# A change to a kernel

A Trainium2 kernel in Tile. Each change is traced through the code before it is run; then its result is given, and at the end why.

## The inputs

From the reference program:

~~~python
kernel_name = 'mk_flamingo_gated_d4_seqx_r4_a2a067'
~~~

The reference program's inputs, by name, type and shape:

~~~text
x: float32 [16, 128, 256]
ctx_1024: float32 [16, 128, 256]
fside_Bx1xSxS2_0: float32 [16, 1, 128, 128]
mask_BxSxS2_bk0: bool [16, 128, 128]
mask_BxS2_bk0: bool [16, 128]
g_xattn: float32 [4]
g_ffn: float32 [4]
L0_xattn_Wq: float32 [256, 256]
L0_xattn_bq: float32 [256]
L0_xattn_Wk: float32 [256, 256]
L0_xattn_bk: float32 [256]
L0_xattn_Wv: float32 [256, 256]
L0_xattn_bv: float32 [256]
L0_xattn_Wo: float32 [256, 256]
L0_xattn_bo: float32 [256]
L0_ffn_router_w: float32 [8, 256]
L0_ffn_gate_w: float32 [8, 704, 256]
L0_ffn_up_w: float32 [8, 704, 256]
L0_ffn_down_w: float32 [8, 256, 704]
L1_xattn_Wq: float32 [256, 256]
L1_xattn_bq: float32 [256]
L1_xattn_Wk: float32 [256, 256]
L1_xattn_bk: float32 [256]
L1_xattn_Wv: float32 [256, 256]
L1_xattn_bv: float32 [256]
L1_xattn_Wout: float32 [256, 256]
L1_xattn_bout: float32 [256]
L1_ffn_gate_w: float32 [8, 256]
L1_ffn_gate_bias: float32 [8]
L1_ffn_w1: float32 [8, 512, 256]
L1_ffn_w2: float32 [8, 256, 512]
L1_ffn_w3: float32 [8, 512, 256]
L1_ffn_sw1: float32 [512, 256]
L1_ffn_sw2: float32 [256, 512]
L1_ffn_sw3: float32 [512, 256]
L2_xattn_Wq: float32 [256, 256]
L2_xattn_bq: float32 [256]
L2_xattn_Wk: float32 [256, 256]
L2_xattn_bk: float32 [256]
L2_xattn_Wv: float32 [256, 256]
L2_xattn_bv: float32 [256]
L2_xattn_Wo: float32 [256, 256]
L2_xattn_bo: float32 [256]
L2_ffn_phi_w: float32 [2048, 256]
L2_ffn_phi_b: float32 [2048]
L2_ffn_expert_w: float32 [64, 256, 256]
L2_ffn_expert_b: float32 [64, 256]
L3_xattn_W_Q: float32 [256, 1024]
L3_xattn_W_K: float32 [256, 1024]
L3_xattn_W_V: float32 [256, 1024]
L3_xattn_W_O: float32 [1024, 256]
L3_ffn_Wq: float32 [256, 512]
L3_ffn_bq: float32 [512]
L3_ffn_bn_gamma: float32 [64]
L3_ffn_bn_beta: float32 [64]
L3_ffn_sub_key0: float32 [32, 32]
L3_ffn_sub_key1: float32 [32, 32]
L3_ffn_expert_down: float32 [256, 256]
L3_ffn_expert_up: float32 [256, 256]
~~~

## The kernel

This version passes the check below. Parts that the changes do not touch are left out, as marked.

~~~python
from contextlib import ExitStack
import numpy as np
import concourse.bacc as bacc
import concourse.bass as bass
import concourse.tile as tile
from concourse import mybir
from concourse._compat import with_exitstack
from concourse.bass_utils import run_bass_kernel_spmd
from concourse.masks import make_identity
F32 = mybir.dt.float32
I32 = mybir.dt.int32
BF16 = mybir.dt.bfloat16
AF = mybir.ActivationFunctionType
ALU = mybir.AluOpType
AX = mybir.AxisListType
P = 128
B, S, D = 16, 128, 256
NH = 16
NG, GT = 4, 512
# ... lines 20 to 22 left out
WSLOT = 4352
NBLK0 = B * S // P + 7
NBLK1 = 2 * B * S // P + 7
@with_exitstack
def flamingo_gated(ctx: ExitStack, tc: tile.TileContext, a, out):
# ... lines 28 to 34 stand in the diff
    psum = ctx.enter_context(tc.tile_pool(name="psum", bufs=8, space=bass.MemoryType.PSUM))
    def bank(name):
# ... lines 37 to 47 stand in the diff
    nc.scalar.activation(gates, gates, AF.Tanh)
    def gate_x(layer):
        return gates[:, layer : layer + 1]
    def gate_f(layer):
        return gates[:, 4 + layer : 5 + layer]
    ident = const.tile([P, P], F32, name="ident")
    make_identity(nc, ident)
# ... lines 55 to 58 left out
    before = const.tile([P, P], F32, name="before")
# ... lines 60 to 70 left out
    tiles = counting(2 * B, P, "tiles")
    parti = const.tile([P, 1], I32, name="parti")
    nc.gpsimd.iota(parti, pattern=[[0, 1]], base=0, channel_multiplier=1)
    part = const.tile([P, 1], F32, name="part")
# ... lines 75 to 77 left out
    parity = const.tile([P, 2], F32, name="parity")
# ... lines 79 to 88 left out
    results = [tc.dram_tile([(2 * B + n) * S, D], F32, name=f"results{i}") for i, n in enumerate((NBLK0, NBLK1))]
    def load_slot(src, cols, name, queue=nc.sync):
        t = wp.tile([P, WSLOT], F32, tag="w", name=name)
        queue.dma_start(out=t[:, 0:cols], in_=src)
# ... lines 93 to 106 stand in the diff
    ctxT = {}
    def load_context(g):
        t = ctxp.tile([P, 2, GT], F32, tag="ctxT", name="ctxT")
# ... lines 110 to 115 stand in the diff
        nc.gpsimd.tensor_scalar(ve, src, eps, 1.0, ALU.add, ALU.mult)
        nc.gpsimd.tensor_tensor(dst, ve, nhalf.to_broadcast([P, n]), ALU.pow)
    def mean_rstd(src, eps=1e-5):
        st = small.tile([P, 6], F32, tag="st", name="st")
        nc.vector.bn_stats(out=st, in_=src)
        mv = small.tile([P, 2], F32, tag="mv", name="mv")
# ... lines 122 to 133 left out
    def layernorm_T(b, dst, keep=None):
        xn = keep
        if xn is None:
            xn = row.tile([P, D], F32, tag="xn", name="xn")
        layernorm(b, xn)
        transposed(xn, dst)
    def add_gated(b, ps, gate):
        nc.vector.scalar_tensor_tensor(xb[b], ps, gate, xb[b], ALU.mult, ALU.add)
    def pipeline(n, *stages):
        for t in range(n + len(stages) - 1):
# ... lines 144 to 296 stand in the diff
                nc.gpsimd.memset(v[:, :, :, 16:32], 0.0)
                vbuf.append(v)
            kTs, qTs, xnTs, probs, outs = {}, {}, {}, {}, {}
            def keys(b):
                g = b // G
                at = b * S % GT
                if at == 0:
                    load_context((b * S // GT + 1) % NG)
                cT = ctxT[b * S // GT][:, :, at : at + gt]
                kT = gp.tile([P, 2, 2, gt], F32, tag="kT", name="kT")
                pk = bank("pk")
# ... lines 308 to 313 left out
                for c in range(2):
                    for i in range(2):
                        nc.scalar.activation(
                            kT[:, c, i, :], pk[:, c * gt : (c + 1) * gt], AF.Identity,
                            bias=bk[:, i, c : c + 1], scale=parity[:, i : i + 1],
# ... lines 319 to 333 left out
            def queries(g):
                qT = gp.tile([P, 2, gt], F32, tag="qT", name="qT")
                pq = bank("pq")
                for c in range(2):
                    for k in range(2):
                        nc.tensor.matmul(
                            pq[:, c * gt : (c + 1) * gt], lhsT=wq[:, k, c * P : (c + 1) * P], rhs=xnTs[g][:, k, :],
                            start=(k == 0), stop=(k == 1),
                        )
                for c in range(2):
                    nc.scalar.activation(
# ... lines 345 to 354 stand in the diff
                if half == 0:
                    probs[b] = [None] * 4
                slot = (2 * half, 2 * half + 1)
                banks = {j: bank(f"sc{j}") for j in slot}
                for c in range(2):
                    for j in slot:
                        r = slice(32 * j, 32 * (j + 1))
# ... lines 362 to 365 left out
                for j in slot:
                    sc = banks[j].rearrange("p (c k) -> p c k", c=4)
                    e = ap.tile([P, 4, S], F32, tag="e", name="e", bufs=8)
                    if bias is not None:
                        nc.vector.tensor_tensor(e, sc, added[b][0].unsqueeze(1).to_broadcast([P, 4, S]), ALU.add)
                        sc = e
                    mx = small.tile([P, 4], F32, tag="mx", name="mx")
# ... lines 373 to 376 left out
            def normalise(b):
                for e in probs[b]:
                    rec = small.tile([P, 4], F32, tag="rec", name="rec")
                    nc.vector.tensor_reduce(rec, e, AX.X, ALU.add)
                    nc.vector.reciprocal(rec, rec)
                    if bias is not None:
                        nc.vector.tensor_scalar(rec, rec, added[b][1], None, ALU.mult)
                    nc.gpsimd.tensor_tensor(e, e, rec.unsqueeze(2).to_broadcast([P, 4, S]), ALU.mult)
            def turn(b, half):
                for j in (2 * half, 2 * half + 1):
                    e = probs[b][j]
                    pe = bank("pe")
                    for c in range(4):
                        nc.tensor.transpose(pe[:, c * P : (c + 1) * P], e[:, c, :], ident)
                    eT = ap.tile([P, 4, S], F32, tag="eT", name="eT", bufs=6)
                    nc.scalar.copy(eT, pe.rearrange("p (c q) -> p c q", c=4))
                    probs[b][j] = eT
# ... lines 394 to 405 left out
                oT = ap.tile([P, 2, S], F32, tag="oT", name="oT")
                nc.scalar.copy(oT, av[:, 0:256].rearrange("p (c t) -> p c t", c=2))
                outs[b] = oT
            def output(b):
                oT = outs.pop(b)
                po = bank("po")
                for k in range(2):
                    nc.tensor.matmul(po[:, 0:D], lhsT=oT[:, k, :], rhs=wo[:, k, :], start=(k == 0), stop=(k == 1))
                add_gated(b, po[:, 0:D], gate_x(layer))
                nc.gpsimd.tensor_tensor(xb[b], xb[b], tgbo, ALU.add)
# ... lines 416 to 439 left out
        xnT = {}
        def norm(b):
            g, i = divmod(b, 4)
            if i == 0:
                xnT[g] = xtp.tile([P, 2, GT], F32, tag="xnT", name="xnT")
            layernorm_T(b, xnT[g][:, :, i * S : (i + 1) * S], keep[b] if keep is not None else None)
# ... lines 446 to 453 left out
    class Routing:
# ... lines 455 to 479 left out
        def fill(self, pool, nblk, cum):
# ... lines 481 to 512 left out
            at = pool.tile([P, n, B], F32, name="at")
# ... lines 514 to 547 left out
            tok = pool.tile([P, nblk], I32, name="tok")
# ... lines 549 to 556 left out
            nc.vector.tensor_tensor(
                past, end[:, 8:16].unsqueeze(1).to_broadcast([P, nblk, 8]),
                count[:, 0:nblk].unsqueeze(2).to_broadcast([P, nblk, 8]), ALU.is_le,
            )
            expert = pool.tile([P, nblk], F32, name="expert")
            nc.vector.tensor_reduce(expert, past, AX.X, ALU.add)
# ... lines 563 to 569 stand in the diff
        table = src.rearrange("e p c -> (e p) c")
        cuts = [(i0, min(256, inter - i0)) for i0 in range(0, inter, 256)]
        with ExitStack() as es:
            mp = es.enter_context(tc.tile_pool(name=f"moe{layer}", bufs=2))
            weights, tokens, hidden, hiddenT = {}, {}, {}, {}
            def fetch(out, of, rows, j):
                nc.gpsimd.indirect_dma_start(
                    out=out, out_offset=None, in_=of,
                    in_offset=bass.IndirectOffsetOnAxis(ap=rows[:, j : j + 1], axis=0),
                )
# ... lines 580 to 582 left out
                xr = mp.tile([P, D], F32, tag="xr", name="xr", bufs=3)
# ... lines 584 to 589 left out
            def gate_up(j, cut):
                i0, m = cut
                wgu = weights[j][:, 0 : 4 * inter].rearrange("p (g c i) -> p c g i", g=2, c=2)
# ... lines 593 to 600 left out
                sg = mp.tile([P, 256], F32, tag="sg", name="sg", bufs=3)
# ... lines 602 to 605 left out
                hT = mp.tile([P, nic, P], F32, tag="hT", name="hT")
# ... lines 607 to 619 left out
            def down(j):
                wd = weights.pop(j)[:, 4 * inter : width].rearrange("p (c d) -> p c d", c=nic)
                hT = hiddenT.pop(j)
                pd = bank("pd")
# ... lines 624 to 629 left out
                nc.vector.tensor_copy(y, pd[:, 0:D])
                i = nc.gpsimd.indirect_dma_start(
                    out=results[layer], in_=y, in_offset=None,
                    out_offset=bass.IndirectOffsetOnAxis(ap=routing.target[:, j : j + 1], axis=0),
                )
                tc.declare_no_dep(i.ins, group=f"results{layer}", reason="each row of results is written once")
                tc.add_to_no_dep_group(f"results{layer}", i.ins)
# ... lines 637 to 642 stand in the diff
                    turn_hidden(t - 1)
                if 0 <= t + 1 < nblk:
                    turn_tokens(t + 1)
                if 0 <= t < nblk:
                    for cut in cuts[1:]:
# ... lines 648 to 666 stand in the diff
            for e in range(n_exp):
                t = load_slot(src[e], 4 * inter + nic * D, f"we{layer}_{e}")
                wg = t[:, 0 : 2 * inter].rearrange("p (c i) -> p c i", c=2)
                wu = t[:, 2 * inter : 4 * inter].rearrange("p (c i) -> p c i", c=2)
                wd = t[:, 4 * inter : 4 * inter + nic * D].rearrange("p (c d) -> p c d", c=nic)
                for g in range(NG):
                    hT = mp.tile([P, nic, GT], F32, tag="hT", name="hT")
                    for ic in range(nic):
                        m = min(P, inter - ic * P)
                        cols = slice(ic * P, ic * P + m)
                        pg = bank("pg")
                        pu = bank("pu")
                        for k in range(2):
                            nc.tensor.matmul(pg[0:m, :], lhsT=wg[:, k, cols], rhs=xnT[g][:, k, :], start=(k == 0), stop=(k == 1))
                        for k in range(2):
                            nc.tensor.matmul(pu[0:m, :], lhsT=wu[:, k, cols], rhs=xnT[g][:, k, :], start=(k == 0), stop=(k == 1))
                        sg = mp.tile([P, GT], F32, tag="sg", name="sg", bufs=3)
                        nc.scalar.activation(sg[0:m, :], pg[0:m, :], AF.Silu)
                        nc.vector.tensor_tensor(hT[0:m, ic, :], sg[0:m, :], pu[0:m, :], ALU.mult)
                    for i in range(4):
                        b = 4 * g + i
                        pd = bank("pd")
                        for ic in range(nic):
                            m = min(P, inter - ic * P)
                            nc.tensor.matmul(
                                pd[:, 0:D], lhsT=hT[0:m, ic, i * S : (i + 1) * S], rhs=wd[0:m, ic, :],
                                start=(ic == 0), stop=(ic == nic - 1),
                            )
                        add_gated(b, pd[:, 0:D], weight(b, e))
    def attention_ffn0():
        with tc.tile_pool(name="r0", bufs=1) as rp:
            wr = rp.tile([P, 2, 8], F32, name="wr0")
            nc.sync.dma_start(out=wr, in_=a["rw0"])
            routing = Routing(0, rp, 1, NBLK0, wr)
            vals = [rp.tile([P, 16], F32, tag=f"lg{i}", name=f"lg{i}") for i in range(2)]
            for t in vals:
                nc.gpsimd.memset(t, SENT)
            def route(b):
                xn = row.tile([P, D], F32, tag="xn", name="xn")
                xT = rp.tile([P, 2, P], F32, tag="rT", name="rT", bufs=2)
                layernorm_T(b, xT, xn)
                nc.sync.dma_start(out=normed[0][b * S : (b + 1) * S, :], in_=xn)
                nc.vector.tensor_copy(vals[b % 2][:, 0:8], routing.logits(b, xT))
                routing.choose(b, vals[b % 2])
# ... lines 711 to 718 stand in the diff
            gb = rp.tile([P, 8], F32, name="gb1")
            nc.sync.dma_start(out=gb, in_=broadcast(a["gb1"], 8))
            routing = Routing(1, rp, 2, NBLK1, wr)
# ... lines 722 to 728 stand in the diff
                if i == 0:
                    xnT[g] = xtp.tile([P, 2, GT], F32, tag="xnT", name="xnT")
                xn = row.tile([P, D], F32, tag="xn", name="xn")
                xT = xnT[g][:, :, i * S : (i + 1) * S]
                layernorm_T(b, xT, xn)
# ... lines 734 to 742 left out
                nc.vector.reciprocal(tot, tot)
                nc.vector.tensor_scalar(lg, lg, tot, None, ALU.mult)
                nc.vector.tensor_tensor(vals[b % 2][:, 0:8], lg, gb, ALU.add)
                routing.choose(b, vals[b % 2])
                nc.vector.tensor_scalar(lg, lg, gate_f(1), None, ALU.mult)
                for t, m in zip(weights, routing.masks):
# ... lines 749 to 766 stand in the diff
            phi = load_slot(a["phi"], 4096, "phi")[:, 0:4096].rearrange("p (c n) -> p c n", c=2)
            yt = [yp.tile([P, 2, D], F32, tag=f"yt{c}", name=f"yt{c}") for c in range(8)]
            top = yp.tile([P, B, 2, 32], F32, name="top")
            xtT, ews, ebs, xs, xsT = {}, {}, {}, {}, {}
            def load_experts(n):
                ews[n] = load_slot(a["ew2"][n], 4096, f"ew{n}")[:, 0:4096].rearrange("p (e c d) -> p e c d", e=8, c=2)
# ... lines 773 to 826 left out
            def fetch(n):
                cw = wp.tile([P, WSLOT], F32, tag="w", name="cw")[:, 0:4096].rearrange("p (i m) -> p i m", i=2)
                nc.sync.dma_start(out=cw, in_=spill[2 * n : 2 * n + 2].rearrange("i p m -> p i m"))
                for i in range(2):
                    cws[2 * n + i] = cw[:, i, :]
# ... lines 832 to 886 left out
            with tc.tile_pool(name="comb", bufs=3) as cp:
# ... lines 888 to 901 left out
                def turn(u):
                    b, q = divmod(u, 4)
                    pt = bank("pt")
                    for c in range(4):
                        nc.tensor.transpose(
                            pt[:, c * P : (c + 1) * P], cws[b][:, (4 * q + c) * P : (4 * q + c + 1) * P], ident
                        )
                    cTs[u] = cp.tile([P, 4, S], F32, tag="cT", name="cT", bufs=5)
                    nc.scalar.copy(cTs[u], pt.rearrange("p (c t) -> p c t", c=4))
# ... lines 911 to 936 left out
    def attention_ffn3():
        norm, xnT = norm_stage()
        attention3(after=[norm])
        with ExitStack() as es:
            kp = es.enter_context(tc.tile_pool(name="pk", bufs=1))
            pp = es.enter_context(tc.tile_pool(name="pw", bufs=2))
# ... lines 943 to 961 left out
            half = kp.tile([P, 1], F32, name="half")
            nc.gpsimd.memset(half, 0.5)
            def inv_norm(dst, sumsq, n):
                nc.gpsimd.tensor_tensor(dst, sumsq, half.to_broadcast([P, n]), ALU.pow)
                nc.vector.tensor_scalar(dst, dst, 1e-12, None, ALU.max)
                nc.vector.reciprocal(dst, dst)
# ... lines 968 to 1005 left out
                t = kp.tile([P, D], F32, tag=f"eh{b}", name="eh")
# ... lines 1007 to 1032 left out
            def score(b):
                q = qT[b // 4][:, :, (b % 4) * S : (b % 4 + 1) * S]
                both = ctxp.tile([P, 2, 4, S], F32, tag="ctxT", name="both")
                q2, qn = both[:, 0], both[:, 1]
                nc.scalar.activation(q2, q, AF.Square, bias=shift, scale=gain)
                nc.scalar.activation(qn, q, AF.Identity, bias=shift, scale=gain)
                pn = bank("pn")
                for c in range(4):
# ... lines 1041 to 1047 stand in the diff
                sc = scored[b % 3]
                nc.scalar.copy(sc[:, :, 0:32], ps.rearrange("p (g k) -> p g k", k=32))
# ... lines 1050 to 1056 stand in the diff
                for h in range(16):
                    nc.vector.max(out=best[:, h, :], in_=sc[:, h, :])
                nc.vector.memset(best[:, :, 4:8], SENT)
                rep = pp.tile([P, 16, 36], F32, tag="rep", name="rep", bufs=1)
# ... lines 1061 to 1068 left out
                wv = w.rearrange("p (h s) k -> p h s k", s=2)
# ... lines 1070 to 1077 left out
                rest = pp.tile([P, 1], F32, tag="rest", name="rest", bufs=3)
# ... lines 1079 to 1084 left out
                picked[b] = pr, rest
            def mix(b):
                pr, rest = picked.pop(b)
                we = bank("we")
                for h in range(8):
# ... lines 1090 to 1100 stand in the diff
                transposed(mixed.pop(b), eT)
                po = bank("po")
                for k in range(2):
                    nc.tensor.matmul(po[:, 0:D], lhsT=eT[:, k, :], rhs=wu[:, k, :], start=(k == 0), stop=(k == 1))
                add_gated(b, po[:, 0:D], gate_f(3))
                nc.sync.dma_start(out=out[b], in_=xb[b])
            for t in range(B + 4):
                if 2 <= t < B + 2:
                    pick(t - 2)
                if t < B:
                    score(t)
                if 3 <= t < B + 3:
# ... lines 1113 to 1119 stand in the diff
                m = rp.tile([P, S], a["mask"].dtype, tag="m", name="m")
                nc.sync.dma_start(out=m, in_=a["mask"][b])
                r = rp.tile([P, S], F32, tag="r", name="r")
                nc.sync.dma_start(out=r, in_=a["rel"][b])
                mf = rp.tile([P, S], F32, tag="mf", name="mf")
                nc.vector.tensor_scalar(mf, m, -1.0, HUGE, ALU.add, ALU.mult)
                f = rp.tile([P, 1], F32, tag="f", name="f")
                nc.vector.tensor_reduce(f, mf, AX.X, ALU.max)
# ... lines 1128 to 1134 stand in the diff
        with tc.tile_pool(name="kpm", bufs=1) as rp:
            m = rp.tile([P, B, S], a["mask_k"].dtype, name="mk")
            nc.sync.dma_start(out=m, in_=a["mask_k"].unsqueeze(0).to_broadcast([P, B, S]))
# ... lines 1138 to 1158 stand in the diff
def _head_slots(w):
    o = np.zeros((*w.shape[:-1], NH, 32), w.dtype)
    o[..., 0:16] = w.reshape(*w.shape[:-1], NH, 16)
    return o.reshape(*w.shape[:-1], NH * 32)
def _attention(wq, bq, wk, bk, wv, wo):
# ... lines 1164 to 1170 left out
def _experts(gate, up, down):
    inter = gate.shape[1]
    nic = -(-inter // P)
# ... lines 1174 to 1180 left out
    shared = [np.concatenate([i[f"L1_ffn_{w}"], i[f"L1_ffn_s{w}"][None]]) for w in ("w1", "w3", "w2")]
# ... lines 1182 to 1185 left out
        ctxT=i["ctx_1024"].reshape(B * S, 2, P).transpose(2, 1, 0),
# ... lines 1187 to 1199 left out
        we1=_experts(*shared),
# ... lines 1201 to 1234 left out
~~~

## The check

Each version is built for the chip and then run in the instruction-level simulator with its race detector on. The run must end, and the outputs must be finite and agree with the reference within bounds. A version can fail by a data race, a semaphore race, a deadlock, NaN or inf, wrong values, a read of memory that it has not written, or a refusal by the build. The simulator fills memory that was never written with NaN and refuses most reads of bytes that still belong to an earlier tile. Tile gives a tile its slot at its first write; tiles of one tag take their slots in the order in which the code first writes them, while other ready work may be reordered; a deadlock over slots is found when the kernel is built.

## Change 1, to the kernel above

~~~diff
--- before.py
+++ after.py
@@ -28,7 +28,7 @@
     nc = tc.nc
     const = ctx.enter_context(tc.tile_pool(name="const", bufs=1))
     resid = ctx.enter_context(tc.tile_pool(name="resid", bufs=1))
-    xtp = ctx.enter_context(tc.tile_pool(name="xtp", bufs=5))
+    xtp = ctx.enter_context(tc.tile_pool(name="xtp", bufs=4))
     wp = ctx.enter_context(tc.tile_pool(name="wp", bufs=4))
     small = ctx.enter_context(tc.tile_pool(name="small", bufs=6))
     row = ctx.enter_context(tc.tile_pool(name="row", bufs=3))
@@ -37,11 +37,11 @@
         return psum.tile([P, 512], F32, tag="ps", name=name)
     def broadcast(ap, n):
         return ap.rearrange("(o n) -> o n", o=1).to_broadcast([P, n])
-    xb = []
-    for b in range(B):
-        t = resid.tile([P, D], F32, tag=f"x{b}", name=f"x{b}")
-        nc.sync.dma_start(out=t, in_=a["x"][b])
-        xb.append(t)
+    xb = [resid.tile([P, D], F32, tag=f"x{b}", name=f"x{b}") for b in range(B)]
+    def load_x(b):
+        nc.sync.dma_start(out=xb[b], in_=a["x"][b])
+    for b in range(2):
+        load_x(b)
     gates = const.tile([P, 8], F32, name="gates")
     nc.sync.dma_start(out=gates[:, 0:4], in_=broadcast(a["g_xattn"], 4))
     nc.sync.dma_start(out=gates[:, 4:8], in_=broadcast(a["g_ffn"], 4))
@@ -93,14 +93,42 @@
         return t
     aw = {}
     def load_attention(layer):
-        t = load_slot(a[f"aw{layer}"], 3592, f"aw{layer}")
-        nc.sync.dma_start(out=t[:, 3592:3848], in_=broadcast(a[f"bv{layer}"], D))
-        nc.sync.dma_start(out=t[:, 3848:4104], in_=broadcast(a[f"bo{layer}"], D))
+        t = wp.tile([P, WSLOT], F32, tag="w", name=f"aw{layer}")
+        src = a[f"aw{layer}"]
+        nc.sync.dma_start(out=t[:, 0:2560], in_=src[:, 0:2560])
+        nc.sync.dma_start(out=t[:, 3340:3596], in_=broadcast(a[f"bv{layer}"], D))
+        tgbo = t[:, 3072:3328]
+        nc.sync.dma_start(out=tgbo, in_=broadcast(a[f"bo{layer}"], D))
+        wo = t[:, 2560:3072].rearrange("p (c m) -> p c m", c=2)
+        bqk = t[:, 3328:3332].rearrange("p (n c) -> p n c", n=2)
+        for i in range(2):
+            for j in range(4):
+                r = slice(64 * i + 16 * j, 64 * i + 16 * (j + 1))
+                part = src[32 * j : 32 * j + 16, :]
+                nc.sync.dma_start(
+                    out=bqk[r], in_=part[:, 3584:3592].rearrange("p (n c i) -> p n c i", n=2, c=2)[:, :, :, i]
+                )
+                nc.sync.dma_start(
+                    out=wo[r], in_=part[:, 2560:3584].rearrange("p (c i m) -> p c i m", c=2, i=2)[:, :, i, :]
+                )
+        bq = t[:, 3332:3334]
+        nc.vector.tensor_scalar(bq, bqk[:, 0, :], 0.25, None, ALU.mult)
+        bk = t[:, 3336:3340].rearrange("p (i c) -> p i c", i=2)
+        for i in range(2):
+            nc.vector.tensor_scalar(bk[:, i, :], bqk[:, 1, :], parity[:, i : i + 1], None, ALU.mult)
+        nc.vector.tensor_scalar(tgbo, tgbo, gate_x(layer), None, ALU.mult)
+        packed = []
+        for n, at in enumerate((3600, 0)):
+            w = t[:, at : at + 512]
+            nc.gpsimd.tensor_copy(
+                w.rearrange("p (g d) -> p g d", d=16),
+                t[:, n * 1024 : (n + 1) * 1024].rearrange("p (g s) -> p g s", s=32)[:, :, 0:16],
+            )
+            packed.append(w.rearrange("p (c m) -> p c m", c=2))
+        wq, wk = packed
         aw[layer] = dict(
-            slots=t,
-            wv=t[:, 2048:2560].rearrange("p (c m) -> p c m", c=2),
-            bv=t[:, 3592:3848],
-            bo=t[:, 3848:4104],
+            wq=wq, wk=wk, wv=t[:, 2048:2560].rearrange("p (c m) -> p c m", c=2), wo=wo,
+            bq=bq, bk=bk, bv=t[:, 3340:3596], tgbo=tgbo,
         )
     load_attention(0)
     ctxp = ctx.enter_context(tc.tile_pool(name="ctxp", bufs=2))
@@ -110,6 +138,8 @@
         nc.sync.dma_start(out=t, in_=a["ctxT"][:, :, g * GT : (g + 1) * GT])
         ctxT[g] = t
     load_context(0)
+    for b in range(2, B):
+        load_x(b)
     def rsqrt(dst, src, eps):
         n = src.shape[-1]
         ve = small.tile([P, n], F32, tag=f"ve{n}", name="ve")
@@ -144,153 +174,142 @@
             for k, stage in enumerate(stages):
                 if 0 <= t - k < n:
                     stage(t - k)
-    def xattn(layer, dh, weights, scale, per_group, bias=None, after=()):
-        rows = 64
-        nr = P // rows
-        nch = NH // nr
-        hv = min(NH, 512 // dh)
-        gt = per_group * S
-        wq, wk, wv, wo = (weights[k] for k in ("wq", "wk", "wv", "wo"))
+    def xattn64(layer, wqk, wvo, bias, after=()):
+        G = 2
+        gt = G * S
+        wq, wk = (wqk[:, n * 2048 : (n + 1) * 2048].rearrange("p (c m) -> p c m", c=2) for n in range(2))
+        wv = wvo[:, 0:2048].rearrange("p (c m) -> p c m", c=2)
+        wo = wvo[:, 2048:4096].rearrange("p (c m) -> p c m", c=8)
         with ExitStack() as es:
             gp = es.enter_context(tc.tile_pool(name=f"qkv{layer}", bufs=2))
             ap = es.enter_context(tc.tile_pool(name=f"att{layer}", bufs=2))
-            vbuf = []
-            for n in range(2):
-                v = gp.tile([P, per_group, NH, rows], F32, tag=f"v{n}", name="v", bufs=1)
-                vbuf.append(v)
-            groups, probs, outs = {}, {}, {}
-            def project(dst, w, src, c):
-                pj = bank("pj")
+            kTs, qTs, vs, xnTs, probs, oTs = {}, {}, {}, {}, {}, {}
+            def keys(g, c):
+                if c == 0:
+                    if g + 1 < NG:
+                        load_context(g + 1)
+                    kTs[g] = wp.tile([P, WSLOT], F32, tag="w", name="kT")[:, 0:4096].rearrange("p (c t) -> p c t", c=8)
+                pk = bank("pk")
                 for k in range(2):
                     nc.tensor.matmul(
-                        pj[:, 0:gt], lhsT=w[:, k, c * P : (c + 1) * P], rhs=src[:, k, 0:gt],
+                        pk, lhsT=wk[:, k, c * P : (c + 1) * P], rhs=ctxT[g][:, k, :], start=(k == 0), stop=(k == 1)
+                    )
+                nc.scalar.copy(kTs[g][:, c, :], pk)
+            def queries(g, c):
+                if c == 0:
+                    qTs[g] = gp.tile([P, 8, gt], F32, tag="qT", name="qT")
+                pq = bank("pq")
+                for i in range(2):
+                    for k in range(2):
+                        nc.tensor.matmul(
+                            pq[:, i * gt : (i + 1) * gt], lhsT=wq[:, k, (c + i) * P : (c + i + 1) * P],
+                            rhs=xnTs[g][:, k, :], start=(k == 0), stop=(k == 1),
+                        )
+                nc.scalar.copy(qTs[g][:, c : c + 2, :], pq.rearrange("p (c t) -> p c t", c=2))
+            def value_rows(b, n):
+                if n == 0:
+                    vs[b] = gp.tile([P, NH * 64], F32, tag="v", name="v", bufs=3)
+                pv = bank("pv")
+                for k in range(2):
+                    nc.tensor.matmul(
+                        pv, lhsT=ctxT[b // 4][:, k, b % 4 * S : (b % 4 + 1) * S], rhs=wv[:, k, n * 512 : (n + 1) * 512],
                         start=(k == 0), stop=(k == 1),
                     )
-                nc.scalar.copy(dst, pj[:, 0:gt])
-            def prepare(b):
-                if b % per_group:
-                    return
-                at = b * S % GT
-                if at == 0:
-                    load_context((b * S // GT + 1) % NG)
-                cT = ctxT[b * S // GT][:, :, at : at + gt]
-                kT = gp.tile([P, nch, gt], F32, tag="kT", name="kT")
-                for c in range(nch):
-                    project(kT[:, c, :], wk, cT, c)
-                v = vbuf[b // per_group % 2]
-                w = hv * dh
-                for i in range(per_group):
-                    for n in range(NH // hv):
-                        pv = bank("pv")
-                        for k in range(2):
-                            nc.tensor.matmul(
-                                pv[:, 0:w], lhsT=cT[:, k, i * S : (i + 1) * S], rhs=wv[:, k, n * w : (n + 1) * w],
-                                start=(k == 0), stop=(k == 1),
-                            )
-                        dst = v[:, i, n * hv : (n + 1) * hv, 0:dh]
-                        pvv = pv[:, 0:w].rearrange("p (h d) -> p h d", d=dh)
-                        nc.vector.tensor_copy(dst, pvv)
-                xnT = xtp.tile([P, 2, GT], F32, tag="xnT", name="xnT")
-                for i in range(per_group):
-                    layernorm_T(b + i, xnT[:, :, i * S : (i + 1) * S])
-                qT = gp.tile([P, nch, gt], F32, tag="qT", name="qT")
-                for c in range(nch):
-                    project(qT[:, c, :], wq, xnT, c)
-                groups[b // per_group] = (qT, kT, v)
-            def scores(b):
-                qT, kT, _ = groups[b // per_group]
-                tok = slice(b % per_group * S, (b % per_group + 1) * S)
-                add, factor = bias(b) if bias is not None else (None, None)
-                tiles = []
-                for c0 in range(0, nch, 4):
-                    banks = [bank(f"sc{j}") for j in range(nr)]
+                nc.vector.tensor_copy(vs[b][:, n * 512 : (n + 1) * 512], pv)
+            def norm(b):
+                if b % G == 0:
+                    xnTs[b // G] = gp.tile([P, 2, gt], F32, tag="xqT", name="xqT")
+                layernorm_T(b, xnTs[b // G][:, :, b % G * S : (b % G + 1) * S])
+            def scores(b, half):
+                if half == 0:
+                    probs[b] = bias(b), {}
+                qT = qTs[b // G][:, :, b % G * S : (b % G + 1) * S]
+                kT = kTs[b // 4][:, :, b % 4 * S : (b % 4 + 1) * S]
+                banks = [bank(f"sc{j}") for j in range(2)]
+                for c in range(4):
+                    for j in range(2):
+                        r = slice(64 * j, 64 * (j + 1))
+                        nc.tensor.matmul(
+                            banks[j][:, c * P : (c + 1) * P], lhsT=qT[r, 4 * half + c, :], rhs=kT[r, 4 * half + c, :],
+                            start=True, stop=True,
+                        )
+                add, tiles = probs[b]
+                for j in range(2):
+                    e = ap.tile([P, 4, S], F32, tag="e", name="e", bufs=8)
+                    nc.vector.tensor_tensor(
+                        e, banks[j].rearrange("p (c k) -> p c k", c=4), add.unsqueeze(1).to_broadcast([P, 4, S]), ALU.add
+                    )
+                    mx = small.tile([P, 4], F32, tag="mx", name="mx")
+                    nc.vector.tensor_reduce(mx, e, AX.X, ALU.max)
+                    nc.vector.tensor_tensor(e, e, mx.unsqueeze(2).to_broadcast([P, 4, S]), ALU.subtract)
+                    nc.scalar.activation(e, e, AF.Exp, scale=0.125)
+                    tiles[half, j] = e
+            def normalise(b):
+                for e in probs[b][1].values():
+                    rec = small.tile([P, 4], F32, tag="rec", name="rec")
+                    nc.vector.tensor_reduce(rec, e, AX.X, ALU.add)
+                    nc.vector.reciprocal(rec, rec)
+                    nc.gpsimd.tensor_tensor(e, e, rec.unsqueeze(2).to_broadcast([P, 4, S]), ALU.mult)
+            def turn(b, half):
+                tiles = probs[b][1]
+                for j in range(2):
+                    e = tiles[half, j]
+                    pe = bank("pe")
                     for c in range(4):
-                        for j in range(nr):
-                            r = slice(rows * j, rows * j + dh)
-                            nc.tensor.matmul(
-                                banks[j][:, c * P : (c + 1) * P], lhsT=qT[r, c0 + c, tok], rhs=kT[r, c0 + c, tok],
-                                start=True, stop=True,
-                            )
-                    for j in range(nr):
-                        sc = banks[j].rearrange("p (c k) -> p c k", c=4)
-                        e = ap.tile([P, 4, S], F32, tag="e", name="e", bufs=7)
-                        if add is not None:
-                            nc.vector.tensor_tensor(e, sc, add.unsqueeze(1).to_broadcast([P, 4, S]), ALU.add)
-                            sc = e
-                        mx = small.tile([P, 4], F32, tag="mx", name="mx")
-                        nc.vector.tensor_reduce(mx, sc, AX.X, ALU.max)
-                        nc.vector.tensor_tensor(e, sc, mx.unsqueeze(2).to_broadcast([P, 4, S]), ALU.subtract)
-                        nc.scalar.activation(e, e, AF.Exp, scale=scale)
-                        rec = small.tile([P, 4], F32, tag="rec", name="rec")
-                        nc.vector.tensor_reduce(rec, e, AX.X, ALU.add)
-                        nc.vector.reciprocal(rec, rec)
-                        if factor is not None:
-                            nc.vector.tensor_scalar(rec, rec, factor, None, ALU.mult)
-                        nc.gpsimd.tensor_tensor(e, e, rec.unsqueeze(2).to_broadcast([P, 4, S]), ALU.mult)
-                        tiles.append((c0, j, e))
-                probs[b] = tiles
-            def values(b):
-                v = groups[b // per_group][2]
-                tiles = probs.pop(b)
-                oT = ap.tile([P, nch, S], F32, tag="oT", name="oT")
-                for c0 in range(0, nch, 4):
-                    av = bank("av")
-                    for t0, j, e in tiles:
-                        if t0 != c0:
-                            continue
-                        pe = bank("pe")
-                        for c in range(4):
-                            nc.tensor.transpose(pe[:, c * P : (c + 1) * P], e[:, c, :], ident)
-                        eT = ap.tile([P, 4, S], F32, tag="eT", name="eT", bufs=3)
-                        nc.scalar.copy(eT, pe.rearrange("p (c q) -> p c q", c=4))
-                        for c in range(4):
-                            nc.tensor.matmul(
-                                av[rows * j : rows * (j + 1), c * P : (c + 1) * P],
-                                lhsT=v[:, b % per_group, nr * (c0 + c) + j, :], rhs=eT[:, c, :],
-                                start=True, stop=True,
-                            )
-                    nc.scalar.copy(oT[:, c0 : c0 + 4, :], av.rearrange("p (c t) -> p c t", c=4))
-                outs[b] = oT
+                        nc.tensor.transpose(pe[:, c * P : (c + 1) * P], e[:, c, :], ident)
+                    eT = ap.tile([P, 4, S], F32, tag="eT", name="eT", bufs=6)
+                    nc.scalar.copy(eT, pe.rearrange("p (c q) -> p c q", c=4))
+                    tiles[half, j] = eT
+            def values(b, half):
+                if half == 0:
+                    oTs[b] = ap.tile([P, 8, S], F32, tag="oT", name="oT")
+                tiles = probs[b][1]
+                av = bank("av")
+                for c in range(4):
+                    for j in range(2):
+                        h = 2 * (4 * half + c) + j
+                        nc.tensor.matmul(
+                            av[64 * j : 64 * (j + 1), c * P : (c + 1) * P], lhsT=vs[b][:, 64 * h : 64 * (h + 1)],
+                            rhs=tiles[half, j][:, c, :], start=True, stop=True,
+                        )
+                nc.scalar.copy(oTs[b][:, 4 * half : 4 * half + 4, :], av.rearrange("p (c t) -> p c t", c=4))
             def output(b):
-                oT = outs.pop(b)
+                oT = oTs.pop(b)
                 po = bank("po")
-                for k in range(nch):
-                    nc.tensor.matmul(po[:, 0:D], lhsT=oT[:, k, :], rhs=wo[:, k, :], start=(k == 0), stop=(k == nch - 1))
+                for k in range(8):
+                    nc.tensor.matmul(po[:, 0:D], lhsT=oT[:, k, :], rhs=wo[:, k, :], start=(k == 0), stop=(k == 7))
                 add_gated(b, po[:, 0:D], gate_x(layer))
-            pipeline(B, prepare, scores, values, output, *after)
-    def xattn16(layer, bias=None, after=()):
-        w, slots = aw[layer], aw[layer]["slots"]
+            for t in range(B + 7 + len(after)):
+                for half in range(2):
+                    if 0 <= t - 4 < B:
+                        scores(t - 4, half)
+                    if 0 <= t - 5 < B:
+                        turn(t - 5, half)
+                    if 0 <= t < B:
+                        keys(t // 4, t % 4 * 2 + half)
+                    if 0 <= t - 2 < B:
+                        queries(t // 2 - 1, t % 2 * 4 + half * 2)
+                    if 0 <= t - 3 < B:
+                        value_rows(t - 3, half)
+                    if half == 0 and t < B:
+                        norm(t)
+                    if 0 <= t - 5 < B:
+                        values(t - 5, half)
+                if 0 <= t - 4 < B:
+                    normalise(t - 4)
+                if 0 <= t - 6 < B:
+                    output(t - 6)
+                for k, stage in enumerate(after):
+                    if 0 <= t - 7 - k < B:
+                        stage(t - 7 - k)
+    def xattn16(layer, bias=None, after=(), joining=None):
+        w = aw[layer]
         G = 2
         gt = G * S
         with ExitStack() as es:
             gp = es.enter_context(tc.tile_pool(name=f"qkv{layer}", bufs=2))
             ap = es.enter_context(tc.tile_pool(name=f"att{layer}", bufs=2))
-            pw = gp.tile([P, 2, 2, D], F32, name="pw", bufs=1)
-            for n in range(2):
-                nc.gpsimd.tensor_copy(
-                    pw[:, n].rearrange("p c (h d) -> p c h d", d=16),
-                    slots[:, n * 1024 : (n + 1) * 1024].rearrange("p (c h s) -> p c h s", c=2, s=32)[:, :, :, 0:16],
-                )
-            wq, wk = pw[:, 0], pw[:, 1]
-            wo = gp.tile([P, 2, D], F32, name="wo", bufs=1)
-            bqk = gp.tile([P, 2, 2], F32, name="bqk", bufs=1)
-            for i in range(2):
-                for j in range(4):
-                    r = slice(64 * i + 16 * j, 64 * i + 16 * (j + 1))
-                    src = a[f"aw{layer}"][32 * j : 32 * j + 16, :]
-                    nc.sync.dma_start(
-                        out=wo[r], in_=src[:, 2560:3584].rearrange("p (c i m) -> p c i m", c=2, i=2)[:, :, i, :]
-                    )
-                    nc.sync.dma_start(
-                        out=bqk[r], in_=src[:, 3584:3592].rearrange("p (n c i) -> p n c i", n=2, c=2)[:, :, :, i]
-                    )
-            tgbo = gp.tile([P, D], F32, name="tgbo", bufs=1)
-            nc.vector.tensor_scalar(tgbo, w["bo"], gate_x(layer), None, ALU.mult)
-            bq = gp.tile([P, 2], F32, name="bq", bufs=1)
-            nc.vector.tensor_scalar(bq, bqk[:, 0, :], 0.25, None, ALU.mult)
-            bk = gp.tile([P, 2, 2], F32, name="bk", bufs=1)
-            for i in range(2):
-                nc.vector.tensor_scalar(bk[:, i, :], bqk[:, 1, :], parity[:, i : i + 1], None, ALU.mult)
+            wq, wk, wo, bq, bk, tgbo = (w[k] for k in ("wq", "wk", "wo", "bq", "bk", "tgbo"))
             vbuf = []
             for n in range(2):
                 v = gp.tile([P, G, 8, 48], F32, tag=f"v{n}", name="v", bufs=1)
@@ -345,10 +364,27 @@
                         qT[:, c, :], pq[:, c * gt : (c + 1) * gt], AF.Identity, bias=bq[:, c : c + 1], scale=0.25
                     )
                 qTs[g] = qT
+            joined = {}
+            def fetch(b):
+                src, picks, _ = joining
+                joined[b] = []
+                for i in range(picks):
+                    y = gp.tile([P, D], F32, tag=f"got{i}", name=f"got{i}", bufs=4)
+                    r0 = (i * B + b) * S
+                    nc.sync.dma_start(out=y, in_=src[r0 : r0 + S, :])
+                    joined[b].append(y)
             def norm(b):
+                if joining is not None:
+                    if b + 3 < B:
+                        fetch(b + 3)
+                    for i, y in enumerate(joined.pop(b)):
+                        add_gated(b, y, joining[2](i, b))
                 if b % G == 0:
                     xnTs[b // G] = gp.tile([P, 2, gt], F32, tag="xqT", name="xqT")
                 layernorm_T(b, xnTs[b // G][:, :, b % G * S : (b % G + 1) * S])
+            if joining is not None:
+                for b in range(3):
+                    fetch(b)
             def scores(b, half):
                 qT, kT = qTs[b // G], kTs[b // G]
                 tok = slice(b % G * S, (b % G + 1) * S)
@@ -563,7 +599,7 @@
             nc.vector.tensor_scalar(expert, expert, 7.0, float(P), ALU.min, ALU.mult)
             self.rows = self.pool.tile([P, nblk], I32, name="rows")
             nc.vector.tensor_scalar(self.rows, expert, part, None, ALU.add)
-    def sorted_experts(routing, src, inter):
+    def sorted_experts(routing, src, inter, lead=None):
         layer, nblk = routing.layer, routing.nblk
         nic = (inter + P - 1) // P
         width = 4 * inter + nic * D
@@ -637,6 +673,8 @@
             for t in range(-3, nblk + 1):
                 if 0 <= t + 3 < nblk:
                     load(t + 3)
+                if t == 0 and lead is not None:
+                    lead()
                 if 0 <= t < nblk:
                     gate_up(t, cuts[0])
                 if 0 <= t - 1 < nblk:
@@ -648,19 +686,6 @@
                         gate_up(t, cut)
                 if 0 <= t - 1 < nblk:
                     down(t - 1)
-    def add_results(routing, pool, weight):
-        for g in range(NG):
-            got = []
-            for i in range(len(routing.masks)):
-                y = pool.tile([P, 4, D], F32, tag=f"got{i}", name=f"got{i}", bufs=2)
-                r0 = (i * B + 4 * g) * S
-                nc.sync.dma_start(
-                    out=y, in_=results[routing.layer][r0 : r0 + GT, :].rearrange("(b p) d -> p b d", p=P)
-                )
-                got.append(y)
-            for j in range(4):
-                for i, y in enumerate(got):
-                    add_gated(4 * g + j, y[:, j, :], weight(i, 4 * g + j))
     def experts(layer, src, n_exp, inter, xnT, weight):
         nic = (inter + P - 1) // P
         with tc.tile_pool(name=f"moe{layer}", bufs=2) as mp:
@@ -711,8 +736,8 @@
             attention0(after=[route])
             routing.solve()
             sorted_experts(routing, a["we0"], 704)
-            add_results(routing, rp, lambda i, b: gate_f(0))
-    def attention_ffn1():
+        return results[0], 1, lambda i, b: gate_f(0)
+    def attention_ffn1(joining):
         with tc.tile_pool(name="r1", bufs=1) as rp:
             wr = rp.tile([P, 2, 8], F32, name="wr1")
             nc.sync.dma_start(out=wr, in_=a["rw1"])
@@ -722,7 +747,7 @@
             vals = [rp.tile([P, 16], F32, tag=f"lg{i}", name=f"lg{i}") for i in range(2)]
             for t in vals:
                 nc.gpsimd.memset(t, SENT)
-            weights = [rp.tile([P, B], F32, tag=f"wt{i}", name=f"wt{i}") for i in range(2)]
+            weights = [const.tile([P, B], F32, tag=f"wt{i}", name=f"wt{i}") for i in range(2)]
             xnT = {}
             def route(b):
                 g, i = divmod(b, 4)
@@ -749,18 +774,19 @@
                     own = small.tile([P, 8], F32, tag="own1", name="own")
                     nc.vector.tensor_tensor(own, lg, m[:, b, :], ALU.mult)
                     nc.vector.tensor_reduce(t[:, b : b + 1], own, AX.X, ALU.add)
-            attention1(after=[route])
-            experts(1, a["we1"][8:9], 1, 512, [xnT[g] for g in range(NG)], lambda b, e: gate_f(1))
+            attention1([route], joining)
             routing.solve()
-            sorted_experts(routing, a["we1"][0:8], 512)
-            add_results(routing, rp, lambda i, b: weights[i][:, b : b + 1])
-    def attention_ffn2():
+            def shared():
+                experts("s", a["we1"][8:9], 1, 512, [xnT[g] for g in range(NG)], lambda b, e: gate_f(1))
+            sorted_experts(routing, a["we1"][0:8], 512, shared)
+        return results[1], 2, lambda i, b: weights[i][:, b : b + 1]
+    def attention_ffn2(joining):
         with ExitStack() as es:
             kept = es.enter_context(ExitStack())
             kp = kept.enter_context(tc.tile_pool(name="keep", bufs=1))
             keep = [kp.tile([P, D], F32, tag=f"k{b}", name=f"k{b}") for b in range(B)]
             norm, xnT = norm_stage(keep)
-            attention2(after=[norm])
+            attention2([norm], joining)
             yp = es.enter_context(tc.tile_pool(name="soft", bufs=1))
             pb = yp.tile([P, 2048], F32, name="phib")
             nc.sync.dma_start(out=pb, in_=broadcast(a["phib"], 2048))
@@ -1041,7 +1067,8 @@
                     nc.tensor.matmul(pn[:, c * 4 : (c + 1) * 4], lhsT=q2[:, c, :], rhs=blk, start=True, stop=True)
                 rn = pp.tile([P, 16], F32, tag="rn", name="rn", bufs=3)
                 nc.vector.tensor_copy(rn, pn[:, 0:16])
-                inv_norm(rn, rn, 16)
+                nc.gpsimd.tensor_tensor(rn, rn, half.to_broadcast([P, 16]), ALU.pow)
+                nc.gpsimd.tensor_scalar(rn, rn, 1e-12, 1.0, ALU.max, ALU.mult)
                 ps = bank("ps")
                 for c in range(4):
                     nc.tensor.matmul(ps[:, c * P : (c + 1) * P], lhsT=qn[:, c, :], rhs=kdT, start=True, stop=True)
@@ -1050,7 +1077,8 @@
                 raw[b], norms[b] = sc, rn
             def pick(b):
                 rn, sc = norms.pop(b), raw.pop(b)
-                w = pp.tile([P, 16, 32], F32, tag="wgt", name="wgt")
+                nc.vector.reciprocal(rn, rn)
+                w = pp.tile([P, 16, 32], F32, tag="wgt", name="wgt", bufs=3)
                 for h in range(16):
                     nc.scalar.activation(w[:, h, :], sc[:, h, 0:32], AF.Exp, scale=rn[:, h : h + 1])
                 best = pp.tile([P, 16, 8], F32, tag="best", name="best")
@@ -1090,11 +1118,10 @@
                     nc.tensor.matmul(
                         we[:, 0:D], lhsT=ident, rhs=pr[:, h].rearrange("p i k -> p (i k)"), start=(h == 0), stop=(h == 7)
                     )
+                    if h == 0:
+                        nc.tensor.matmul(we[:, D - 1 : D], lhsT=ident, rhs=rest, start=False, stop=False)
                 ew = pp.tile([P, D], F32, tag="ew", name="ew")
                 nc.vector.tensor_tensor(ew, eh[b], we[:, 0:D], ALU.mult)
-                nc.vector.scalar_tensor_tensor(
-                    ew[:, D - 1 : D], eh[b][:, D - 1 : D], rest, ew[:, D - 1 : D], ALU.mult, ALU.add
-                )
                 mixed[b] = ew
             def apply(b):
                 eT = pp.tile([P, 2, P], F32, tag="eT", name="eT")
@@ -1113,7 +1140,7 @@
                     mix(t - 3)
                 if t >= 4:
                     apply(t - 4)
-    def attention1(after):
+    def attention1(after, joining):
         load_attention(1)
         with tc.tile_pool(name="rel", bufs=3) as rp:
             def bias(b):
@@ -1128,7 +1155,7 @@
                 nc.vector.tensor_scalar(f, f, -1.0, None, ALU.is_ge)
                 nc.vector.scalar_tensor_tensor(r, r, 0.25, mf, ALU.mult, ALU.add)
                 return r, f
-            xattn16(1, bias, after)
+            xattn16(1, bias, after, joining)
     def attention3(after):
         wa = load_slot(a["wqk3"], 4096, "wqk3", nc.gpsimd)
         wb = load_slot(a["wvo3"], 4096, "wvo3", nc.gpsimd)
@@ -1138,21 +1165,15 @@
             def bias(b):
                 mf = rp.tile([P, S], F32, tag="mf", name="mf", bufs=2)
                 nc.vector.tensor_scalar(mf, m[:, b, :], -HUGE, None, ALU.mult)
-                return mf, None
-            weights = dict(
-                wq=wa[:, 0:2048].rearrange("p (c m) -> p c m", c=2),
-                wk=wa[:, 2048:4096].rearrange("p (c m) -> p c m", c=2),
-                wv=wb[:, 0:2048].rearrange("p (c m) -> p c m", c=2),
-                wo=wb[:, 2048:4096].rearrange("p (c m) -> p c m", c=8),
-            )
-            xattn(3, 64, weights, 0.125, 2, bias, after)
+                return mf
+            xattn64(3, wa, wb, bias, after)
     def attention0(after):
         xattn16(0, after=after)
-    def attention2(after):
+    def attention2(after, joining):
         load_attention(2)
-        xattn16(2, after=after)
-    for block in (attention_ffn0, attention_ffn1, attention_ffn2, attention_ffn3):
-        block()
+        xattn16(2, after=after, joining=joining)
+    attention_ffn2(attention_ffn1(attention_ffn0()))
+    attention_ffn3()
 def _rows(w, c):
     n = w.shape[-1]
     return w.reshape(*w.shape[:-2], c, P, n).swapaxes(-3, -2).reshape(*w.shape[:-2], P, c * n)
~~~

### Trace

1. Hunks in order.
- `xtp` bufs 5 to 4 (tag "xnT").
- `xb` tiles declared; 0 and 1 load early, 2..15 after `load_context(0)`.
- `load_attention`: wq, wk, wo, bq, bk, bv, tgbo now live in one `wp` slot (tag "w", 4352 columns).
- `xattn` replaced by `xattn64`: kT in `wp` slots, tags qT, v (3), xqT, e (8), eT (6), oT, banks "ps" (8).
- `xattn16`: `fetch`/`norm` join `results` rows through "got{i}" (4).
- `sorted_experts`: `lead()` at t == 0; `add_results` removed; `weights` moved to `const`.
- ffn3: `inv_norm` split between GpSimd and `pick`; "wgt" bufs 3; `rest` added by a matmul into `we`.
- The calls pass `joining`.

2. Slot layout: 0:2560 raw wq, wk, wv; wo 2560:3072; tgbo 3072:3328; bqk 3328:3332; bq 3332:3334; bk 3336:3340; bv 3340:3596; packed wq 3600:4112. The ranges are disjoint, and 4112 < 4352.
- The eight `r` slices (64i+16j) cover partitions 0..127 of wo and bqk, so the scalings read written bytes.
- `parity` and `gates` are created above `load_attention(0)`.
- The local `part` shadows the outer name only inside this function.

3. Does packing overwrite its source? n=0 reads 0:1024 and writes 3600:4112. n=1 reads 1024:2048 and writes 0:512, which the first copy has read. Tile orders that write after the read from the access history. "(g s)" with 32 groups equals the old c·16+h order. wv at 2048:2560 is untouched, so the values match the old `pw`.

4. Is `xtp` with 4 slots enough? `xattn64` takes "xqT" from `gp` and no longer uses "xnT". Layers 1, 2 and 3 each hold xnT[0..3], and their readers finish inside that layer's ffn. In layer 1 `shared()` reads them at t == 0 of `sorted_experts`, before layer 2's norm. Four live tiles fit four slots.

5. Context ring, `ctxp` bufs 2. `keys(g,0)` loads g+1 at t=4g.
- ctx1 at t=0 takes the free slot beside ctx0.
- ctx2 at t=4 needs ctx0 released. ctx0's last reader is `value_rows(3)` at t=6, later in code.
- Can that reader run without ctx2? It needs a bank and a "v" slot for vs[3]. That slot is vs[0]'s, freed by `values(0,1)` at t=5, which needs `scores(0)`, `turn(0)` and kT0, among others, but nothing from ctx2.
- The first reader of ctx2 is `keys(2,0)` at t=8, after t=6.
- The `after` norm, starting t=7, adds no sync-queue work in between. The blocked load is a late write, not a cycle.
- ctx3 at t=8 follows the same pattern, and g=3 loads nothing.
- On entry `ctxT[0]` is the tile reloaded by `load_context((3+1) % NG)` in layer 2. Later "both" tiles of this tag follow releases at t=14 and t=18.

6. `wp` in layer 3: wa, wb and kT0, kT1 fill four slots. kT2 is first written at t=8. kT0's last reader is `scores(3,1)` at t=7, so its slot is free. kT3 at t=12 follows `scores(7,1)` at t=11. Each kT gets c = t%4·2+half = 0..7, complete at t=4g+3 and first read at t=4g+4. The ffn3 weight loads are left out.

7. Queries: t=2,3 give g=0, c = 0,2,4,6, two chunks each, a full bank of 2·256. `norm(1)` is at t=1, before them. qT[0] is read at t=4,5. qT[2] is first written at t=6, in time for two slots. xqT[2] is written at t=4 after xqT[0]'s last read at t=3. The last trip, t=17, gives g=7, and `scores(15)` runs at t=19.

8. v ring: vs[b] is first written at t=b+3, half 0. vs[b-3] was last read at t=b+2, half 1. Three slots suffice. Head h = 2·chunk+j matches the old `nr*(c0+c)+j`, and columns 64h stay below 1024.

9. e ring: at step t, `scores(b,0)` adds 2 to the 4 of b-1 (6 live); `turn(b-1,0)` frees 2; half 1 repeats this. The peak is 6 of 8. eT lives 2 at a time. `normalise(b)` at t=b+4 sees `e` tiles, since `turn` replaces them at t=b+5. `mf` is used in both halves of one step, and it is scaled as before (add, max, exp 0.125).

10. PSUM in `xattn64`: the two row tiles write separate `banks[j]`. `av` takes column tiles on quadrants 0-1 and 2-3 with single start/stop matmuls, so clearing bits loses nothing. In `pq`, group i=0 ends before i=1 starts. Each bank's reader follows its matmuls in code, so the ring of 8 drains.

11. Joining. Rows (i·B+b)·S match the old r0 plus j·128. Three fetches are prefetched, then `fetch(b+3)` is the fourth live tile, and got[b-1] is already consumed. The add precedes `layernorm_T(b)`. `keys` read only the context. The read of `results` sits directly after `sorted_experts`, as `add_results` did. The no-dep group holds only the scatter instructions, so the reads still depend on them. `weights` outlives pool r1 through `const`. The call site of `norm` in `xattn16` is left out.

12. `lead()`: `shared` reads xnT, adds to xb, and takes one "w" slot. At t=0 loads 0..3 are issued. If expert weights share tag "w" with 4 slots, does `wes_0` block? Its readers need only xnT and banks. Slot release for block 0 needs `gate_up(0)` and `down(0)`, later on the same engines and bank tag, which would close a cycle. `load` is left out; `weights` is fetched in `mp` context, and the printed lines do not show `wp` there. The pools "moe1" and "moes" now coexist; the total cannot be formed.

13. GpSimd `tensor_scalar` with max, mult on SBUF `rn`: operands are legal. `rn` comes from a VectorE copy out of PSUM. The reciprocal now runs once in `pick(b)` at t=b+2. "rn" has 3 slots, and `pick(t-2)` precedes `score(t)`.

14. `mix`: h=0 has `start=True`, which clears the bank's bits and sets them on columns 0..255 for all quadrants. The added matmul has `start=False` into column 255. The Trainium skill, "PSUM — Partial Sum Buffer", states that such a matmul adds where the bit is set. So we[:,255] gains `rest`, and eh·(we+rest) equals the removed line. "TensorE: Matmul & The Clock Gate" gives matmuls program order. On a one-column fp32 moving operand the Trainium skill does not say; `routing` and `pn` show only wider ones.

15. Forecast. No printed line gives a race, stale read or wrong index. The riskiest new access is the ctx2 load at t=4, which waits on a reader two steps later; it closes because `value_rows(3)` depends on nothing from ctx2. Open risks are SBUF space with both expert pools live, and slots around `lead()`, both decided by omitted lines. A pass is expected.

Verdict before the run: it passes the check (chance of passing: 66 in 100).

### Result

The version deadlocked.

~~~text
DeadlockException: Deadlock detected!
Tile ctxT_10363 (needed by I-10364, InstDMACopy from kernel.py::138) is waiting for a slot of tag 'ctxT' (without tag= or offset=, a tile's tag is its name) of pool 'ctxp' (bufs=2); all of that tag's slots are held by ctxT_6565, ctxT_9878.
Tile wes_0_7881 (needed by I-7882, InstDMACopy from kernel.py::92) is waiting for a slot of tag 'w' of pool 'wp' (bufs=4); all of that tag's slots are held by we1_7841, we1_7849, we1_7857, we1_7870.
Tile xr_8150 (needed by I-8153, InstDMACopy from kernel.py::612) is waiting for a slot of tag 'xr' (without tag= or offset=, a tile's tag is its name) of pool 'moe1' (bufs=3); all of that tag's slots are held by xr_7853, xr_7861, xr_7874.
If the tiles on a line above must be live at the same time, raise bufs= for their tag or give some of them another tag.
  line 1252, in kernel: with tile.TileContext(nc) as tc:
~~~

## Trying a fix

Step 12 raised this cycle and left it open. The message settles it: `we1_7841`, `we1_7849`, `we1_7857` and `we1_7870` hold all four slots of tag 'w', so `wes_0_7881` starves. `xr_8150` and `ctxT_10363` wait behind it. `lead()` must come before the fourth `load`.

~~~diff
--- before.py
+++ after.py
@@ -672,8 +672,8 @@
                 tc.add_to_no_dep_group(f"results{layer}", i.ins)
             for t in range(-3, nblk + 1):
+                if t == 0 and lead is not None:
+                    lead()
                 if 0 <= t + 3 < nblk:
                     load(t + 3)
-                if t == 0 and lead is not None:
-                    lead()
                 if 0 <= t < nblk:
                     gate_up(t, cuts[0])
~~~

At t == 0 only blocks 0, 1 and 2 hold 'w' slots, so `wes_0` takes the fourth. Its readers need only `xnT` and banks, so they finish and `load(3)` inherits the slot; later loads wait as in layer 0. No tile or byte is added. The remaining risk is a fault that the deadlock hid: layer 3's new rings, the `rest` matmul, or a race in the joined reads. A pass is more likely than not. Chance of passing: 77 in 100.

The patched version passed the check.

The patch passed the check, though it was not run on a chip. It cures the fault and keeps the joined reads and the late shared expert. It gives up one overlap: block 3's weight load now waits for the last use of `wes_0`. "`lead()` must come before the fourth `load`" is too strong: another tag or a fifth slot could also have broken the cycle. That `xr_8150` waits behind the cycle rests partly on left-out lines.

## Why change 1 failed

The check's rule decides: tiles of one tag are first written in code order. Block 0's slot is free only after `down(0)` has read its weights. The "ps" bank `pd` of `down(0)` comes behind the shared expert's `pg` and `pu`, whose matmuls read the missing weights. The matmul lines of `gate_up` are left out, but `pd` alone closes the cycle. Before the change, `experts` ran ahead of `sorted_experts`, when no block of the sorted experts held a "w" slot.

On a chip. The build stops while the instructions are being ordered, so no program exists and nothing reaches a chip.

The trace in hindsight. Step 12 described the exact cycle, then let it go: "`weights` is fetched in `mp` context, and the printed lines do not show `wp` there". It leaned toward `mp` without testing which pool fits. The allocation is left out, but the printed numbers point to `wp`. For layer 0, `width = 4 * inter + nic * D` is 4·704 + 6·256 = 4352, exactly `WSLOT`. The other printed "w" tiles use fewer columns: 4112, 4096 or 3072. The loop also loads four blocks by `t = 0`, equal to `wp`'s `bufs=4`.

Step 15 then listed "slots around `lead()`" as merely open and ranked the ctx2 load, which closes, as riskiest. Step 11's "directly after `sorted_experts`" is loose: `load_attention` and the attention setup now come between. The ring counts of steps 5 to 9 hold on recount, and the patched version passed with them unchanged.

To carry over. When a stage that allocates a tile is moved into a loop that prefetches, count the tiles of that tag already claimed at the insertion point against `bufs`, and check whether their release needs anything that is ordered behind the inserted stage, such as a tile of a tag that the inserted stage writes first. Where the prefetch's allocation is not visible, match its width against the slot constant to identify the likely pool.
